# Two-layer relational graph attention network with residual and layer norm

A Trainium2 kernel in raw Bass, and a series of changes to it. Each change is traced through the code, then its result is given.

The kernel packs edges into a dense count tensor `Ct` per relation, and transposes the node features into `xT` through PSUM, one bank per batch, with `x_tr` and `xt_ready` pairing tensor and scalar engine. Each layer then transforms the features per relation, stages the rows in `stg1` or `stg2`, stores them to DRAM and streams them back through a ring of five SBUF buffers. Attention weights are built as exponentials on the scalar engine, masked by `Ct` on the vector engine and multiplied with the ring rows on the tensor engine. One SBUF arena is cut several times, so buffers of different phases share bytes. All ordering across engines and DMAs is by explicit semaphore counts; each DMA adds 16.

## The inputs

The reference program's inputs, by name, type and shape:

~~~text
x: float32 [1250, 768]
src: int32 [40000]
dst: int32 [40000]
edge_type_3: int32 [40000]
L0_gnn_W1: float32 [3, 768, 768]
L0_gnn_q1: float32 [768, 4]
L0_gnn_k1: float32 [768, 4]
L0_gnn_b1: float32 [768]
L0_gnn_W2: float32 [3, 768, 768]
L0_gnn_q2: float32 [768, 1]
L0_gnn_k2: float32 [768, 1]
L0_gnn_b2: float32 [768]
~~~

## The kernel

This version passes the check below. Parts that the changes do not touch are left out, as marked.

~~~python
from contextlib import ExitStack
import concourse.bass as bass
from concourse import mybir
P = 128
F32 = mybir.dt.float32
F32R = mybir.dt.float32r
BF16 = mybir.dt.bfloat16
I32 = mybir.dt.int32
U32 = mybir.dt.uint32
U16 = mybir.dt.uint16
ALU = mybir.AluOpType
ACT = mybir.ActivationFunctionType
AX = mybir.AxisListType.X
SLOPE = 0.2
Z_EPS = 1e-16
LN_EPS = 1e-5
BIG = 1e30
CODE_DST = 8192
CODE_TYPE = 2048
WIN = 8
RUN = 3
GRAN = 32
def rgat(nc, x, src, dst, etype, W1, q1, k1, b1, W2, q2, k2, b2, out):
    N, F = x.shape
    E = src.shape[0]
    R = W1.shape[0]
    H = q1.shape[1]
    HD = F // H
    KT = F // P
    NT = (N + P - 1) // P
    NP = NT * P
    TAIL = N - (NT - 1) * P
    RS = R * NT
    HP = H // 2
    QC = 2 * R * H
    QC2 = 2 * R
    HF = F // 2
    EP = 125
    EC = E // EP
    NW = NP // WIN
    SW = NW // 2
    WM = RS * WIN
    RUNL = RUN * P
    NROW = E // GRAN
    PADL = RUNL
    XB = 2 * (HD + 1)
    DH = NP // 2
    DT = NT // 2
    XW = F + 2
    assert EP * EC == E and R == 3 and H == 4 and WM * 2 <= 512 and NW <= 2 * P and HD * 2 == HF
    code_d = nc.dram_tensor("code_d", [E + PADL], F32).ap()
    runs_d = nc.dram_tensor("runs_d", [NROW, RUNL], F32).ap()
    xr_d = nc.dram_tensor("xr_d", [RS, 2, P, XB], F32).ap()
    xr2_d = nc.dram_tensor("xr2_d", [RS, P, XW], F32).ap()
    ab_d = nc.dram_tensor("ab_d", [QC, NP], F32).ap()
    ab2_d = nc.dram_tensor("ab2_d", [QC2, NP], F32).ap()
    with ExitStack() as ctx:
        def sb(name, shape, dt=F32):
            return ctx.enter_context(nc.sbuf_tensor(name, shape, dt))
        def sem(name):
            return ctx.enter_context(nc.semaphore(name))
# ... lines 62 to 87 left out
        ARENA = 22432
        ar = sb("arena", [P, ARENA])
        arena_at = nc.sbuf_base - ARENA * 4
        ps = [ctx.enter_context(nc.psum_tensor(f"ps{i}", [P, 512], F32)) for i in range(8)]
        def cut(at, n):
            assert at + n <= ARENA, (at, n)
            return ar[:, at:at + n]
        WS = KT * F
        wslot = [cut(i * WS, WS).rearrange("p (k f) -> p k f", k=KT) for i in range(2)]
        pos = [2 * WS]
        def take(n):
            pos[0] += n
            return cut(pos[0] - n, n)
# ... lines 101 to 104 left out
        NE = 2 * RUN * SW
# ... lines 106 to 110 left out
        G = take(NW)
# ... lines 112 to 114 left out
        NOH = 4 * RUN
# ... lines 116 to 123 left out
        WT = [s[:, 0:F] for s in stg]
        stg1 = [s.rearrange("p (a c) -> p a c", a=2) for s in stg]
        pos[0] = 0
        NX = 5
# ... lines 128 to 130 left out
        hst = take(DT * HF).rearrange("p (t f) -> p t f", t=DT)
        hmn = take(DT * HF).rearrange("p (t f) -> p t f", t=DT)
        abr_at = pos[0]
        abr = take(R * 4 * DH).rearrange("p (r c d) -> p r c d", r=R, c=4)
        def take_r(name, n):
            pos[0] += -pos[0] % 8
            take(n)
            return nc.alloc_sbuf_tensor_at(name, [P, n], F32R, offset=arena_at + (pos[0] - n) * 4)
        WH = KT * HF
        w2raw = cut(abr_at, WH)
        pos[0] = abr_at + WH
        w2_hi, w2_lo = [take_r("w2_hi0", WH)], [take_r("w2_lo0", WH)]
        stg2_at = ARENA - 2 * (HF + 2)
        assert pos[0] <= stg2_at
        stg2 = [cut(stg2_at + i * (HF + 2), HF + 2) for i in range(2)]
        pos[0] = 0
        w2_hi.append(take_r("w2_hi1", WH))
        w2_lo.append(take_r("w2_lo1", WH))
        xt_hi = [take_r(f"xt_hi{i}", F) for i in range(2)]
        xt_lo = [take_r(f"xt_lo{i}", F) for i in range(2)]
        Mk2 = take(R * NP).rearrange("p (h d) -> p h d", h=R)
        cneg2 = [take(NP // 2).bitcast(BF16) for _ in range(2)]
        assert pos[0] <= abr_at
        pos[0] = 0
        GT = 4
        ost = take(GT * F).rearrange("p (t f) -> p t f", t=GT)
        xres = take(GT * F).rearrange("p (t f) -> p t f", t=GT)
        g1 = [take(512) for _ in range(2)]
        g2 = [take(512) for _ in range(2)]
        g_hi = [take_r(f"g_hi{i}", 512) for i in range(2)]
        g_lo = [take_r(f"g_lo{i}", 512) for i in range(2)]
        x_hi = [take_r(f"x_hi{i}", XW + XW % 8) for i in range(2)]
        x_lo = [take_r(f"x_lo{i}", XW + XW % 8) for i in range(2)]
        st6 = take(GT * 12).rearrange("p (t s) -> p t s", t=GT)
        mv = take(GT * 2).rearrange("p (t s) -> p t s", t=GT)
        assert pos[0] <= abr_at
        pos[0] = abr_at
        ab2r = take(R * 2 * 512).rearrange("p (r c d) -> p r c d", r=R, c=2)
        x2ring = [take(XW) for _ in range(NX)]
        assert pos[0] <= stg2_at
        names = """edges_in x_in qv_in bias_in consts x_zero code_ready pad_ready code_out runs_out ranks row_ready
        rows_in off_ready runs_in run_tr ed_ready flag_sum flag_tot flag_ready x_tr xt_ready wt_tr wt_ready wq_done
        wq_ready qk_done qk_ready oh c_done c_ready fb_built fb_used fb_done fb_free fb_c fb_evac
        t_done t_evac ones_in mk_step mk_cneg mk_ready mk_tr mk_red ab_ready ab_tr ab_rows ab_out
        e_ready e_max e2_free a_ready a_used g_done h_sum h_max o_sum h_lin h_exp h_ready h_tr ht_ready ht_free
        o_var o_std o_ready o_out chain pool_ready x_hi_ready x2_free xb_ready o_norm x_rest w2_in w2_hi_ready w2_ready
        xt_hi_ready xt_lo_ready""".split()
        S = {n: sem(n) for n in names}
        w_in = [sem(f"w_in{i}") for i in range(2)]
        xr_out = [sem(f"xr_out{i}") for i in range(2)]
        xr_in = [sem(f"xr_in{i}") for i in range(NX)]
        ab_in = [sem(f"ab_in{i}") for i in range(R)]
        xres_in = sem("xres_in")
        class Layer:
            pass
        def layer(H, qv, wqk, qk, ks, mk, mx, ab, C, abd, n):
            v = Layer()
            v.H, v.qv, v.wqk, v.qk, v.ks, v.mk, v.mx, v.ab, v.C, v.abd, v.n = H, qv, wqk, qk, ks, mk, mx, ab, C, abd, n
            v.units = [[(r, h) for h in range(H)] for r in range(R)] if H > 1 else [[(r, 0) for r in range(R)]]
            return v
# ... lines 191 to 194 left out
        WOFF = [0, 3, 6]
        NU = 2 * RS
        W2_AT = [3, 5]
        MK2_AT, AB2_AT = 47, 54
        GROUPS = [(0, 4), (4, 7), (7, 10)]
        BASE = [0, 0, 6]
        NG1 = 4
        NST = NG1 * RS
        RING = NX
        PAIRS = NW // 2
        LOGITS_AT = R * KT + 2
        T_AT = LOGITS_AT + NT
        MAX_AT = 8
        AB_AT = 12
        MK_AT = 5
        HT_AT = [0, 3, 6]
        HT_OUT_AT = [4, 7, 9]
        XG = 4
        NB_X = 3 * KT
        def bank1(g, i):
            return ps[(DT * g + i) % 8]
        def ht_banks(g):
            return bank1(g + 1, DT), bank1(g + 1, DT + 1)
        def bank2(g, i, b):
            return ps[(BASE[g] + 2 * i + b) % 8]
        def group1(g):
            return g % 2, g // 2
        def store_out(sp, g):
            t0, t1 = GROUPS[g]
            for t in range(t0, t1):
                m = TAIL if t == NT - 1 else P
                sp.wait_ge(S["o_ready"], t + 1)
                sp.dma_start(out[t * P:t * P + m, :], ost[0:m, t - t0, :]).then_inc(S["o_out"], 16)
        def weights(n):
            return wslot[n % 2]
        def landed(n):
            return w_in[n % 2], 16 * (n // 2 + 1)
        def used(n):
            lay, r = n // 6, n % 3
            if n % 6 < 3:
                return S["wq_done"], (lay * R + r + 1) * KT
            return S["t_done"], (lay * R + r + 1) * NT
        block = ctx.enter_context(nc.Block())
        @block.sync
        def _(sp):
            for t, a in ((dsti, dst), (srci, src), (eti, etype)):
                sp.dma_start(t[0:EP, :], a.rearrange("(p c) -> p c", p=EP)).then_inc(S["edges_in"], 16)
            for q, k, t in ((q1, k1, qv1), (q2, k2, qv2)):
                h = t.shape[2] // 2
                sp.dma_start(t[:, :, 0:h], q.rearrange("(k p) h -> p k h", p=P), allow_slow_non_contiguous=True).then_inc(S["qv_in"], 16)
                sp.dma_start(t[:, :, h:2 * h], k.rearrange("(k p) h -> p k h", p=P), allow_slow_non_contiguous=True).then_inc(S["qv_in"], 16)
            sp.wait_ge(S["code_ready"], 1)
            sp.dma_start(code_d[0:E].rearrange("(p c) -> p c", p=EP), code[0:EP, :]).then_inc(S["code_out"], 16)
            sp.dma_start(code_d[E:E + PADL].rearrange("(a c) -> a c", a=1), f1[0:1, 0:PADL]).then_inc(S["code_out"], 16)
            sp.wait_ge(S["code_out"], 32)
            every = bass.AP(code_d.tensor, 0, [[GRAN, NROW], [1, RUNL]])
            sp.dma_start(runs_d[:, :], every).then_inc(S["runs_out"], 16)
            sp.wait_ge(S["x_zero"], 1)
            sp.wait_ge(S["rows_in"], 32)
            sp.dma_start(x_sb[:, 0:XG, :], x[0:XG * P, :].rearrange("(t p) f -> p t f", p=P)).then_inc(S["x_in"], 16)
            sp.wait_ge(S["runs_in"], 32)
            sp.dma_start(x_sb[:, XG:NT - 1, :], x[XG * P:(NT - 1) * P, :].rearrange("(t p) f -> p t f", p=P)).then_inc(S["x_rest"], 16)
            sp.dma_start(x_sb[0:TAIL, NT - 1, :], x[(NT - 1) * P:N, :]).then_inc(S["x_rest"], 16)
            def load_w(n):
                if n >= 2:
                    sp.wait_ge(*used(n - 2))
                w = (W1, W1, W2)[n // 3][n % 3]
                sp.dma_start(weights(n), w.rearrange("(k p) f -> p k f", p=P)).then_inc(w_in[n % 2], 16)
            def load_w2(h):
                if h:
                    sp.wait_ge(S["w2_ready"], 2 * h)
                w = W2[h // 2].rearrange("(k p) f -> p k f", p=P)[:, :, (h % 2) * HF:(h % 2 + 1) * HF]
                sp.dma_start(w2raw.rearrange("p (k f) -> p k f", k=KT), w).then_inc(S["w2_in"], 16)
            load_w(0)
            load_w(1)
# ... lines 270 to 273 left out
            for n in range(RS):
                sp.wait_ge(S["t_evac"], n + 1)
                sp.dma_start(xr_d[n].rearrange("a p c -> p a c"), stg1[n % 2]).then_inc(xr_out[n % 2], 16)
                if n % NT == NT - 1:
                    load_w(5 + n // NT)
            def ab_store(lay):
                sp.wait_ge(S["ab_rows"], lay.n + 1)
                sp.dma_start(lay.abd[:, :], lay.rows[0:lay.C, :]).then_inc(S["ab_out"], 16)
                sp.wait_ge(S["ab_out"], 16 * (lay.n + 1))
            load_w(8)
            ab_store(L1)
            for i in range(2):
                sp.wait_ge(xr_out[i], 16 * RS // 2)
            def load_ab1(g, r):
                hp, dh = group1(g)
                c = r * 8 + hp * 4
                sp.dma_start(abr[:, r, :, :], ab_d[c:c + 4, dh * DH:(dh + 1) * DH].partition_broadcast(P)).then_inc(ab_in[r], 16)
# ... lines 291 to 294 left out
            for g in range(NG1):
                hp, dh = group1(g)
                for r in range(R):
                    with sp.Fori(0, NT // NX) as j:
                        for i in range(NX):
                            sp.wait_ge(S["a_used"], j * NX + ((g * R + r) * NT + i + 1))
                            sp.dma_start(xring[i], xr_d[bass.ds(j * NX + (r * NT + i), 1), hp].squeeze(0)).then_inc(xr_in[i], 16)
                    sp.wait_ge(S["e_ready"], (g * R + r + 1) * NT)
                    if g + 1 < NG1:
# ... lines 304 to 306 left out
            def load_ab2(g, r):
                t0, t1 = GROUPS[g]
                w = (t1 - t0) * P
                sp.dma_start(ab2r[:, r, :, 0:w], ab2_d[r * 2:r * 2 + 2, t0 * P:t1 * P].partition_broadcast(P)).then_inc(ab_in[r], 16)
            load_w2(1)
            for u in range(NU):
                n, b = u // (2 * NT) * NT + u % NT, u // NT % 2
                sp.wait_ge(S["t_evac"], RS + u + 1)
                w = HF + 2 - 2 * b
                sp.dma_start(xr2_d[n][:, b * (HF + 2):b * (HF + 2) + w], stg2[u % 2][:, 0:w]).then_inc(xr_out[u % 2], 16)
                if u % NT == W2_AT[-1] + 1 and u // NT + 2 < 2 * R:
                    load_w2(u // NT + 2)
                if u == AB2_AT + 1:
                    ab_store(L2)
                    for r in range(R):
                        load_ab2(0, r)
                if u == NU - 4:
                    for i in range(2):
                        sp.wait_ge(xr_out[i], 16 * (RS // 2 + NT))
                    for i in range(NX):
                        sp.dma_start(x2ring[i], xr2_d[i]).then_inc(xr_in[i], 16)
            def load_x(g):
                for t in range(*GROUPS[g]):
                    m = TAIL if t == NT - 1 else P
                    sp.dma_start(xres[0:m, t - GROUPS[g][0], :], x[t * P:t * P + m, :]).then_inc(xres_in, 16)
            for g, (t0, t1) in enumerate(GROUPS):
                for r in range(R):
                    if (g, r) == (0, 1):
                        for i in range(2):
                            sp.wait_ge(xr_out[i], 16 * (RS // 2 + NU // 2))
                    with sp.Fori(1 if (g, r) == (0, 0) else 0, NT // NX) as j:
                        for i in range(NX):
                            sp.wait_ge(S["x2_free"], j * NX + ((g * R + r) * NT + i + 1))
                            sp.dma_start(x2ring[i], xr2_d[bass.ds(j * NX + (r * NT + i), 1)].squeeze(0)).then_inc(xr_in[i], 16)
                    if g + 1 < len(GROUPS):
                        sp.wait_ge(S["e_ready"], NST + (g * R + r + 1) * NT)
                        load_ab2(g + 1, r)
                    if r == 0:
                        if g:
                            sp.wait_ge(S["o_sum"], t0)
                        else:
                            sp.wait_ge(S["t_done"], RS + NU)
                        load_x(g)
                    if r == 1 and g:
                        store_out(sp, g - 1)
            store_out(sp, len(GROUPS) - 1)
            sp.wait_ge(S["o_out"], 16 * NT)
        @block.gpsimd
        def _(pool):
            nc.gpsimd.memset(ident[:, :], 0.0).then_inc(S["pool_ready"], 1)
            pool.wait_ge(S["pool_ready"], 1)
            io = dict(allow_small_or_imprecise_dtypes=True)
            nc.gpsimd.affine_select(out=ident[:, :], in_=ident[:, :], compare_op=ALU.not_equal, fill=1.0,
                                    base=0, pattern=[[-1, P]], channel_multiplier=1).then_inc(S["consts"], 1)
            nc.gpsimd.iota(wrow, [[1, NW]], base=0, channel_multiplier=0, **io).then_inc(S["consts"], 1)
            nc.gpsimd.iota(small[:, 0:2], [[SW, 2]], base=0, channel_multiplier=1, **io).then_inc(S["consts"], 1)
            nc.gpsimd.memset(onesf[:, :], 1.0).then_inc(S["consts"], 1)
            nc.gpsimd.iota(wid, [[SW, 2], [0, RUN], [1, SW]], base=0, channel_multiplier=0, **io).then_inc(S["consts"], 1)
            nc.gpsimd.iota(i_m[:, :], [[1, WM]], base=0, channel_multiplier=0, **io).then_inc(S["consts"], 1)
            nc.gpsimd.iota(i_s[:, :], [[1, P]], base=0, channel_multiplier=0, **io).then_inc(S["consts"], 1)
            nc.gpsimd.memset(zm[:, :], 0.0).then_inc(S["consts"], 1)
            pool.wait_ge(S["code_out"], 32)
            pool.wait_ge(S["row_ready"], 1)
            for s in range(2):
                nc.gpsimd.indirect_dma_start(rowb[0:SW, s, :], None, code_d[0:E].rearrange("(p c) -> p c", c=EC),
                                             bass.IndirectOffsetOnAxis(smalli[0:SW, s:s + 1], 0)).then_inc(S["rows_in"], 16)
            pool.wait_ge(S["off_ready"], 1)
            pool.wait_ge(S["runs_out"], 16)
            for s in range(2):
                nc.gpsimd.indirect_dma_start(runb[0:SW, s, :], None, runs_d[:, :],
                                             bass.IndirectOffsetOnAxis(smalli[0:SW, 2 + s:3 + s], 0)).then_inc(S["runs_in"], 16)
            pool.wait_ge(S["wq_done"], R * KT)
            for s in range(2):
                nc.gpsimd.memset(stg1[s].rearrange("p a (h c) -> p a h c", h=2)[:, :, :, HD], 1.0).then_inc(S["ones_in"], 1)
            for g in range(NG1 - 1):
                pool.wait_ge(S["h_sum"], DT * (g + 1))
                nc.gpsimd.tensor_scalar(hmn, hst, 0.0, None, ALU.min).then_inc(S["h_lin"], 1)
                nc.gpsimd.tensor_scalar(hst, hst, 0.0, -1.0, ALU.max, ALU.add).then_inc(S["h_max"], 1)
                pool.wait_ge(S["h_max"], g + 1)
                pool.wait_ge(S["h_exp"], g + 1)
                nc.gpsimd.tensor_tensor(hst, hst, hmn, ALU.add).then_inc(S["h_ready"], 1)
            pool.wait_ge(S["h_tr"], 3 * NG1)
            for s in range(2):
                nc.gpsimd.memset(stg2[s][:, HF:HF + 2], 1.0).then_inc(S["ones_in"], 1)
            pool.wait_ge(S["bias_in"], 32)
            for g, (t0, t1) in enumerate(GROUPS):
                pool.wait_ge(xres_in, 16 * t1)
                for t in range(t0, t1):
                    m = TAIL if t == NT - 1 else P
                    nc.gpsimd.tensor_tensor(xres[0:m, t - t0, :], xres[0:m, t - t0, :], b2b[0:m, :], ALU.add).then_inc(S["xb_ready"], 1)
        @block.scalar
        def _(act):
            copy = ACT.Copy
            n = 0
            for t0 in range(0, NT, XG):
                for kt in range(KT):
                    w = min(XG, NT - t0) * P
                    act.wait_ge(S["x_tr"], n + 1)
                    nc.scalar.activation(xT[:, kt, t0 * P:t0 * P + w], ps[n % 2][:, 0:w], copy).then_inc(S["xt_ready"], 1)
                    n += 1
            def wq_out(lay, i):
                act.wait_ge(S["wq_done"], lay.n * R * KT + i + 1)
                r, kt = i // KT, i % KT
                o = lay.wqk[:, kt, :].rearrange("p (a r h) -> p a r h", a=2, r=R)[:, :, r, :]
                nc.scalar.activation(o, ps[6 + i % 2][:, 0:2 * lay.H].rearrange("p (a h) -> p a h", a=2), copy).then_inc(S["wq_ready"], 1)
            def wt_out(lay, i):
                act.wait_ge(S["wt_tr"], lay.n * R * KT + i + 1)
                if i >= 2:
                    act.wait_ge(S["wq_done"], lay.n * R * KT + i - 1)
                for b in range(2):
                    last = nc.scalar.activation(WT[i % 2][:, b * HF:(b + 1) * HF], ps[2 + 2 * (i % 2) + b][:, 0:HF], copy)
                last.then_inc(S["wt_ready"], 1)
            def logits(lay):
                act.wait_ge(S["qk_done"], (lay.n + 1) * NT)
                v = ps[6][:, 0:NT * lay.C].rearrange("p (t c) -> p t c", t=NT)
                nc.scalar.activation(lay.qk[:, :, :], v, copy)
                nc.scalar.activation(lay.ks[:, :, :], v[:, :, lay.C // 2:], copy, scale=SLOPE).then_inc(S["qk_ready"], 1)
            def transform_out(n):
                if n == 0:
                    act.wait_ge(S["ones_in"], 2)
                act.wait_ge(S["t_done"], n + 1)
                if n >= 2:
                    act.wait_ge(xr_out[n % 2], 16 * (n // 2))
                for b in range(2):
                    o = stg1[n % 2][:, b, :].rearrange("p (h c) -> p h c", h=2)[:, :, 0:HD]
                    last = nc.scalar.activation(o, ps[2 + 2 * (n % 2) + b][:, 0:HF].rearrange("p (h c) -> p h c", h=2), copy)
                last.then_inc(S["t_evac"], 1)
# ... lines 434 to 449 left out
            def ab_rows(lay):
                act.wait_ge(S["ab_tr"], lay.n + 1)
                for b in range(3):
                    w = min(512, NP - 512 * b)
                    last = nc.scalar.activation(lay.rows[0:lay.C, b * 512:b * 512 + w], ps[(0, 1, 6)[b]][0:lay.C, 0:w], copy)
                last.then_inc(S["ab_rows"], 1)
            for n in range((PAIRS - 1 - T_AT) // KT, RS):
                transform_out(n)
            for i in range(2):
                act.wait_ge(xr_out[i], 16 * RS // 2)
            for i in range(R * KT + 1):
                if i < R * KT:
# ... lines 462 to 466 left out
            def ht_out(g, c):
                hp, dh = group1(g)
                a, b = ht_banks(g)
                act.wait_ge(S["h_tr"], 3 * g + c + 1)
                nc.scalar.activation(xT[:, hp * 3 + c, dh * DH:dh * DH + 512], a[:, :], copy)
                nc.scalar.activation(xT[:, hp * 3 + c, dh * DH + 512:(dh + 1) * DH], b[:, 0:DH - 512], copy).then_inc(S["ht_ready"], 1)
            def exp_min(g):
                act.wait_ge(S["h_lin"], g + 1)
                nc.scalar.activation(hmn, hmn, ACT.Exp).then_inc(S["h_exp"], 1)
# ... lines 476 to 492 left out
            def w2_upper(h, i):
                o = slice(i * WH // 2, (i + 1) * WH // 2)
                act.wait_ge(S["w2_in"], 16 * (h + 1))
                if h >= 2:
                    act.wait_ge(S["t_done"], RS + (h - 1) * NT)
                nc.scalar.activation(w2_hi[h % 2][:, o], w2raw[:, o], copy).then_inc(S["w2_hi_ready"], 1)
            def xt_upper(u):
                if u >= 2:
                    act.wait_ge(S["t_done"], RS + u - 1)
                t = u % NT
                nc.scalar.activation(xt_hi[u % 2][:, :].rearrange("p (k s) -> p k s", k=KT), xT[:, :, t * P:(t + 1) * P], copy).then_inc(S["xt_hi_ready"], 1)
            def unit_out(u):
                act.wait_ge(S["t_done"], RS + u + 1)
                if u == 0:
                    act.wait_ge(S["ones_in"], 4)
                if u >= 2:
                    act.wait_ge(xr_out[u % 2], 16 * (RS // 2 + u // 2))
                nc.scalar.activation(stg2[u % 2][:, 0:HF], ps[2 + u % 2][:, 0:HF], copy).then_inc(S["t_evac"], 1)
            for i in range(2):
                w2_upper(0, i)
# ... lines 513 to 531 left out
            def deviations(g, i0, i1):
                act.wait_ge(S["o_var"], GROUPS[g][0] + i1)
                nc.scalar.activation(mv[:, i0:i1, 1], mv[:, i0:i1, 1], ACT.Sqrt).then_inc(S["o_std"], i1 - i0)
            def normalise(g, i):
                t = GROUPS[g][0] + i
                act.wait_ge(S["o_norm"], t + 1)
                nc.scalar.activation(ost[:, i, :], ost[:, i, :], ACT.Identity, bias=mv[:, i, 0:1], scale=mv[:, i, 1:2]).then_inc(S["o_ready"], 1)
            for g, (t0, t1) in enumerate(GROUPS):
                w = (t1 - t0) * P
                for r in range(R):
                    act.wait_ge(ab_in[r], 16 * (NG1 + g + 1))
                    for t in range(NT):
# ... lines 544 to 546 left out
                        nc.scalar.activation(g2[t % 2][:, 0:w], ab2r[:, r, 1, 0:w], ACT.Exp, bias=ks2[:, t, r:r + 1]).then_inc(S["e_ready"], 1)
                        act.wait_ge(xr_in[t % NX], 16 * (step // NX + 1))
                        act.wait_ge(S["a_used"], RING + step - 1)
                        nc.scalar.activation(x_hi[t % 2][:, 0:XW], x2ring[t % NX], copy).then_inc(S["x_hi_ready"], 1)
                        if (r, t) == (1, 0) and g:
                            deviations(g - 1, 0, GROUPS[g - 1][1] - GROUPS[g - 1][0])
# ... lines 553 to 556 left out
                deviations(g, i, i + 1)
                if i:
                    normalise(g, i - 1)
            normalise(g, n - 1)
        @block.tensor
        def _(pe):
            mm = nc.tensor.matmul
            pe.wait_ge(S["consts"], 8)
            pe.wait_ge(S["ranks"], 1)
            for s in range(2):
                last = mm(ps[7][0:SW, s:s + 1], G[0:EP, s * SW:(s + 1) * SW], onesf[0:EP, 0:1], start=True, stop=True)
            last.then_inc(S["ranks"], 1)
            n = 0
            for t0 in range(0, NT, XG):
                if t0 == 0:
                    pe.wait_ge(S["x_in"], 16)
                if t0 == XG:
                    pe.wait_ge(S["runs_in"], 32)
                    for s in range(2):
                        for t in range(RUN):
                            c = (s * RUN + t) * SW
                            last = nc.tensor.transpose(ps[7][:, c:c + SW], runb[0:SW, s, t * P:(t + 1) * P], ident[0:SW, 0:SW])
                    last.then_inc(S["run_tr"], 1)
                    pe.wait_ge(S["x_rest"], 32)
                for kt in range(KT):
                    if n >= 2:
                        pe.wait_ge(S["xt_ready"], n - 1)
                    for t in range(t0, min(t0 + XG, NT)):
                        last = nc.tensor.transpose(ps[n % 2][:, (t - t0) * P:(t - t0 + 1) * P], x_sb[:, t, kt * P:(kt + 1) * P], ident[:, :])
                    last.then_inc(S["x_tr"], 1)
                    n += 1
            def wt_transposes(lay, i):
                r, kt = i // KT, i % KT
                n = WOFF[2 * lay.n] + r
                if kt == 0:
                    pe.wait_ge(*landed(n))
                if i >= 2:
                    pe.wait_ge(S["wt_ready"], lay.n * R * KT + i - 1)
                elif lay is L2:
                    pe.wait_ge(S["t_evac"], RS)
# ... lines 597 to 613 left out
            def logits(lay, t):
                if t == 0:
                    pe.wait_ge(S["wq_ready"], (lay.n + 1) * R * KT)
                for kt in range(KT):
                    last = mm(ps[6][:, t * lay.C:(t + 1) * lay.C], xT[:, kt, t * P:(t + 1) * P], lay.wqk[:, kt, :],
                              start=kt == 0, stop=kt == KT - 1)
                last.then_inc(S["qk_done"], 1)
            def transform_tile(r, t, kt):
                i = r * NT + t
                if kt == 0:
# ... lines 624 to 634 left out
            def transform(r, t0=0):
                for t in range(t0, NT):
                    for kt in range(KT):
                        transform_tile(r, t, kt)
            def unit(u):
                h = u // NT
                if u % NT == 0:
                    pe.wait_ge(S["w2_ready"], 2 * (h + 1))
                pe.wait_ge(S["xt_lo_ready"], u + 1)
                if u >= 2:
                    pe.wait_ge(S["t_evac"], RS + u - 1)
                for kt in range(KT):
                    for n, (a, w) in enumerate(((xt_hi, w2_hi), (xt_hi, w2_lo), (xt_lo, w2_hi))):
                        last = mm(ps[2 + u % 2][:, 0:HF], a[u % 2][:, kt * P:(kt + 1) * P], w[h % 2][:, kt * HF:(kt + 1) * HF],
                                  start=kt == 0 and n == 0, stop=kt == KT - 1 and n == 2)
                last.then_inc(S["t_done"], 1)
            pe.wait_ge(S["flag_sum"], 1)
            mm(ps[7][0:1, 0:1], small[:, 8:9], onesf[:, 0:1], start=True, stop=True).then_inc(S["flag_tot"], 1)
            pe.sem_inc(S["c_done"], 2)
            pe.wait_ge(S["xt_ready"], NB_X)
            for pair in range(PAIRS):
                h = pair % 2
                pe.wait_ge(S["oh"], pair + 1)
                pe.wait_ge(S["c_ready"], pair + 1)
                for c in range(2):
                    for t in range(RUN):
                        n = (h * 2 + c) * RUN + t
                        last = mm(ps[h][:, c * WM:(c + 1) * WM], ohs[n], ohm[n], start=t == 0, stop=t == RUN - 1)
                last.then_inc(S["c_done"], 1)
# ... lines 664 to 686 left out
            def mk_transpose(lay, u, t):
                u0 = u if lay is L1 else R
                if t == 0:
                    pe.wait_ge(S["mk_step"], (u + 1) * NT * H if lay is L1 else RS * (H + 1))
                i = u0 * NT + t
                if i >= 2:
                    pe.wait_ge(S["mk_red"], i - 1)
                for c in range(len(lay.units[u])):
                    last = nc.tensor.transpose(ps[6 + i % 2][:, c * P:(c + 1) * P], lay.M[u0 % 2][:, c, t * P:(t + 1) * P], ident[:, :])
                last.then_inc(S["mk_tr"], 1)
            def mk_transposes(lay, u):
                for t in range(NT):
                    mk_transpose(lay, u, t)
            def ab_transposes(lay, wq):
                pe.wait_ge(S["ab_ready"], lay.n + 1)
                pe.wait_ge(S["wq_ready"], wq)
                for t in range(NT):
                    last = nc.tensor.transpose(ps[(0, 1, 6)[t // 4]][0:lay.C, (t % 4) * P:(t % 4 + 1) * P], lay.ab[:, t, :], ident[:, :])
                last.then_inc(S["ab_tr"], 1)
# ... lines 706 to 730 left out
            def h_transposes(g, c):
                a, b = ht_banks(g)
                pe.wait_ge(S["h_ready"], g + 1 + (c if g == NG1 - 1 else 0))
                if 3 * g + c:
                    pe.wait_ge(S["ht_ready"], 3 * g + c)
                for t in range(DT):
                    last = nc.tensor.transpose((a, b)[t // 4][:, (t % 4) * P:(t % 4 + 1) * P], hst[:, t, c * P:(c + 1) * P], ident[:, :])
                last.then_inc(S["h_tr"], 1)
# ... lines 739 to 741 left out
            for g in range(NG1):
# ... lines 743 to 748 left out
                def step(r, t):
                    pe.wait_ge(S["a_ready"], r * NT + (g * RS + t + 1))
                    pe.wait_ge(xr_in[t % NX], r * (16 * NT // NX) + 16 * (g * RS // NX + t // NX + 1))
                    for h in range(2):
                        for i in range(DT):
                            o = h * (HD + 1)
                            last = mm(bank1(g, i)[:, o:o + HD + 1], e1[t % 5][:, h, i * P:(i + 1) * P], xring[t % NX][:, o:o + HD + 1],
                                      start=False, stop=True, skip_group_check=True)
                    last.then_inc(S["a_used"], 1)
# ... lines 758 to 776 left out
            pe.wait_ge(S["ab_rows"], 2)
            pe.wait_ge(S["t_evac"], RS + NU)
            for g, (t0, t1) in enumerate(GROUPS):
                for i in range(t1 - t0):
                    if g:
                        pe.wait_ge(S["o_sum"], GROUPS[g - 1][0] + (i + 1 if g == 1 else max(i, 1)))
                    for b in range(2):
                        mm(bank2(g, i, b)[:, 0:HF + 2], zm[:, 0:P], zm[:, 0:HF + 2], start=True, stop=False, skip_group_check=True)
# ... lines 785 to 795 left out
        def _(dve):
            V = nc.vector
            links = [0]
            def link(ins):
                links[0] += 1
                ins.then_inc(S["chain"], 1)
                dve.wait_ge(S["chain"], links[0])
            V.memset(x_sb[:, NT - 1, :], 0.0).then_inc(S["x_zero"], 1)
            V.memset(f1[0:1, 0:PADL], float(2047 * CODE_DST)).then_inc(S["chain"], 1)
            links[0] += 1
            dve.wait_ge(S["edges_in"], 48)
# ... lines 807 to 814 left out
            link(V.tensor_scalar(small[0:SW, 4:6], ps[7][0:SW, 0:2], -1.0, 0.0, ALU.add, ALU.max))
            V.tensor_copy(smalli[0:SW, 0:2], small[0:SW, 4:6]).then_inc(S["row_ready"], 1)
            dve.wait_ge(S["rows_in"], 32)
            for s in range(2):
                link(V.tensor_scalar(tmpf[0:SW, :], rowb[0:SW, s, :], small[0:SW, 2 + s:3 + s], 0.0, ALU.is_lt, ALU.add,
# ... lines 820 to 822 left out
            link(V.tensor_copy(smalli[0:SW, 2:4], small[0:SW, 10:12]))
            V.tensor_scalar(smalli[0:SW, 2:4], smalli[0:SW, 2:4], GRAN.bit_length() - 1, None, ALU.logical_shift_right).then_inc(S["off_ready"], 1)
            def unpack(codes, p, n, dsth, dstl, rs, t0, t1, slo_o):
                link(V.tensor_scalar(t0, codes, P - 1, None, ALU.bitwise_and))
                link(V.tensor_copy(slo_o, t0))
                link(V.tensor_scalar(t0, codes, 7, 63, ALU.logical_shift_right, ALU.bitwise_and))
                link(V.tensor_scalar(t1, codes, 11, 3, ALU.logical_shift_right, ALU.bitwise_and))
                link(V.scalar_tensor_tensor(rs, t1, float(NT - 16), t0, ALU.mult, ALU.add))
                link(V.tensor_scalar(t0, codes, 13, WIN - 1, ALU.logical_shift_right, ALU.bitwise_and))
                link(V.scalar_tensor_tensor(rs, rs, float(WIN), t0, ALU.mult, ALU.add))
                link(V.tensor_scalar(t0, codes, 16, None, ALU.logical_shift_right))
                link(V.tensor_copy(dsth, t0))
            dve.wait_ge(S["run_tr"], 1)
            link(V.tensor_copy(edi, ps[7][:, 0:NE]))
            unpack(edi, P, NE, f0, None, f1, u0, u1, slo)
# ... lines 838 to 844 left out
            with dve.Fori(0, 2) as s:
                with dve.Fori(0, SW // 4) as j:
                    for h in range(2):
                        dve.wait_ge(S["c_done"], s * (SW // 2) + j * 2 + (h + 1))
                        w = slo_w[:, bass.ds(s * SW + j * 4 + h * 2, 2), :]
                        V.tensor_tensor(oh_s[:, h * 2 * RUN:(h + 1) * 2 * RUN, :].rearrange("p (c t) s -> p c t s", c=2),
# ... lines 851 to 891 left out
                def mask(i):
                    if i >= 2:
                        dve.wait_ge(S["mk_step"], ends[i - 2])
                    V.tensor_scalar(lay.cneg[i % 2], Ct[:, i % RS, :], 0.0, -BIG, ALU.is_equal, ALU.mult).then_inc(S["mk_cneg"], 1)
# ... lines 896 to 916 left out
            def reduce(lay, u, t):
                u0 = u if lay is L1 else R
                n = len(lay.units[u])
                i = u0 * NT + t
                dve.wait_ge(S["mk_tr"], i + 1)
                o = lay.mk[:, t, u, :] if lay is L1 else lay.mk[:, t, :, 0]
                V.reduce_max(o, ps[6 + i % 2][:, 0:n * P].rearrange("p (c s) -> p c s", c=n), AX).then_inc(S["mk_red"], 1)
            def shifts(lay):
                dve.wait_ge(S["mk_red"], (R if lay is L1 else R + 1) * NT)
                H_ = lay.H
                q = lay.qk[:, :, 0:R * H_].rearrange("p t (r h) -> p t r h", r=R)
# ... lines 928 to 958 left out
            def attention1(g, r, t):
                hp, dh = group1(g)
                step = r * NT + (g * RS + t)
                dve.wait_ge(S["e_ready"], step + 1)
                V.tensor_tensor(e1[t % 5], e1[t % 5], e2[t % 2], ALU.max).then_inc(S["e2_free"], 1)
                dve.wait_ge(S["e2_free"], step + 3)
                cc = Ct[:, r * NT + t, dh * DH:(dh + 1) * DH].unsqueeze(1) if isinstance(r, int) else \
                    Ct[:, bass.ds(r * NT + t, 1), dh * DH:(dh + 1) * DH]
                V.scalar_tensor_tensor(e1[t % 5], e1[t % 5], 1.0, cc.broadcast_to([P, 2, DH]), ALU.min, ALU.mult).then_inc(S["a_ready"], 1)
            def rows1(g):
                hp, dh = group1(g)
# ... lines 970 to 991 left out
            def w2_lower(h, i):
                o = slice(i * WH // 2, (i + 1) * WH // 2)
                dve.wait_ge(S["w2_hi_ready"], 2 * h + i + 1)
                V.tensor_tensor(w2_lo[h % 2][:, o], w2raw[:, o], w2_hi[h % 2][:, o], ALU.subtract).then_inc(S["w2_ready"], 1)
            def xt_lower(u):
                t = u % NT
                dve.wait_ge(S["xt_hi_ready"], u + 1)
                k6 = dict(k=KT)
                V.tensor_tensor(xt_lo[u % 2][:, :].rearrange("p (k s) -> p k s", **k6), xT[:, :, t * P:(t + 1) * P],
                                xt_hi[u % 2][:, :].rearrange("p (k s) -> p k s", **k6), ALU.subtract).then_inc(S["xt_lo_ready"], 1)
# ... lines 1002 to 1005 left out
            for c in range(3):
                o = slice(c * P, (c + 1) * P)
                V.tensor_scalar(hmn[:, :, o], hst[:, :, o], 0.0, None, ALU.min).then_inc(S["h_lin"], 1)
            for c in range(3):
                o = slice(c * P, (c + 1) * P)
# ... lines 1011 to 1017 left out
            def mask2(i):
                if i >= 2:
                    dve.wait_ge(S["mk_step"], RS * H + i - 1)
                V.tensor_scalar(cneg2[i % 2], Ct[:, i, :], 0.0, -BIG, ALU.is_equal, ALU.mult).then_inc(S["mk_cneg"], 1)
# ... lines 1022 to 1048 left out
            def attention2(g, r, t):
# ... lines 1050 to 1058 left out
                hi, lo = g_hi[t % 2][:, 0:w], g_lo[t % 2][:, 0:w]
                V.tensor_copy(hi, v).then_inc(S["chain"], 1)
                links[0] += 1
                dve.wait_ge(S["x_hi_ready"], step - NST + 1)
                V.tensor_tensor(x_lo[t % 2][:, 0:XW], x2ring[t % NX], x_hi[t % 2][:, 0:XW], ALU.subtract).then_inc(S["x2_free"], 1)
                dve.wait_ge(S["chain"], links[0])
                V.tensor_tensor(lo, v, hi, ALU.subtract).then_inc(S["e2_free"], 1)
                dve.wait_ge(S["e2_free"], step + 3)
                dve.sem_inc(S["a_ready"], 1)
            z2 = small[:, 16:16 + GT]
            def rows2(g):
                t0, t1 = GROUPS[g]
                dve.wait_ge(S["a_used"], RING + NST + (g + 1) * RS)
                if g:
                    dve.wait_ge(S["o_out"], 16 * t0)
                for i in range(t1 - t0):
                    last = V.tensor_scalar(z2[:, i:i + 1], bank2(g, i, 0)[:, HF:HF + 1], Z_EPS, None, ALU.add)
                link(last)
                link(V.reciprocal(z2[:, 0:t1 - t0], z2[:, 0:t1 - t0]))
                for i in range(t1 - t0):
                    k = TAIL if t0 + i == NT - 1 else P
                    dve.wait_ge(S["xb_ready"], t0 + i + 1)
                    for b in range(2):
                        last = V.scalar_tensor_tensor(ost[0:k, i, b * HF:(b + 1) * HF], bank2(g, i, b)[0:k, 0:HF], z2[0:k, i:i + 1],
# ... lines 1083 to 1088 left out
            def statistics(g, i0, i1):
                dve.wait_ge(S["o_sum"], GROUPS[g][0] + i1)
                for i in range(i0, i1):
                    for b in range(2):
                        last = V.bn_stats(st6[:, i, b * 6:(b + 1) * 6], ost[:, i, b * HF:(b + 1) * HF])
                link(last)
                for i in range(i0, i1):
                    last = V.bn_aggr(mv[:, i, :], st6[:, i, :])
                link(last)
                V.tensor_scalar(mv[:, i0:i1, 1], mv[:, i0:i1, 1], LN_EPS, None, ALU.add).then_inc(S["o_var"], i1 - i0)
            def scales(g, i0, i1):
                dve.wait_ge(S["o_std"], GROUPS[g][0] + i1)
                link(V.reciprocal(mv[:, i0:i1, 1], mv[:, i0:i1, 1]))
                V.scalar_tensor_tensor(mv[:, i0:i1, 0], mv[:, i0:i1, 0], -1.0, mv[:, i0:i1, 1], ALU.mult, ALU.mult).then_inc(S["o_norm"], i1 - i0)
# ... lines 1103 to 1118 left out
_INS = ["x", "src", "dst", "edge_type_3", "L0_gnn_W1", "L0_gnn_q1", "L0_gnn_k1", "L0_gnn_b1",
        "L0_gnn_W2", "L0_gnn_q2", "L0_gnn_k2", "L0_gnn_b2"]
def kernel(**inputs):
# ... lines 1122 to 1127 left out
    for name in _INS:
        a = _np.ascontiguousarray(inputs[name])
        arrays[f"in_{name}"] = a
        args.append(nc.dram_tensor(f"in_{name}", a.shape, _mybir.dt.from_np(a.dtype), kind="ExternalInput").ap())
    out = nc.dram_tensor("out", inputs["x"].shape, _mybir.dt.float32, kind="ExternalOutput").ap()
# ... lines 1133 to 1136 left out
~~~

## The check

Each version is built for the chip and then run in the instruction-level simulator with its race detector on. The run must end, and the outputs must be finite and agree with the reference within bounds. A version can fail by a data race (a PSUM bank conflict among them), a semaphore race, a deadlock, NaN or inf, wrong values, a read of memory that it has not written, or a refusal by the build. The simulator fills memory that was never written with NaN and refuses most reads of bytes that still belong to an earlier tile.

## Change 1, to the kernel above

~~~diff
--- before.py
+++ after.py
@@ -398,9 +398,9 @@
         def _(act):
             copy = ACT.Copy
             n = 0
-            for t0 in range(0, NT, XG):
-                for kt in range(KT):
-                    w = min(XG, NT - t0) * P
+            for kt in range(KT):
+                for t0 in range(0, NT, 4):
+                    w = min(4, NT - t0) * P
                     act.wait_ge(S["x_tr"], n + 1)
                     nc.scalar.activation(xT[:, kt, t0 * P:t0 * P + w], ps[n % 2][:, 0:w], copy).then_inc(S["xt_ready"], 1)
                     n += 1
~~~

The change reorders the scalar engine's xT copy loop so that kt is the outer loop and t0 the inner one, with XG written as 4. Two things are to be checked: whether the n-th copy's kt and t0 match the transposes the tensor engine put n-th into ps[n % 2], and whether each copy's width w covers only columns those transposes wrote.

The tensor engine still runs `for t0 in range(0, NT, XG):` outside and `for kt in range(KT):` inside, with `NT` = 10, `KT` = 6 and `XG` = 4. Its batch n holds kt = n % 6 and t0 = 4·(n // 6). The new scalar loop gives copy n the values kt = n // 3 and t0 = 4·(n % 3). Copy n is paired with batch n by `act.wait_ge(S["x_tr"], n + 1)` and the bank index `n % 2`. Batch 1 puts nodes 0 to 511 of feature block 1 into `ps[1]`; copy 1 writes them to `xT[:, 0, 512:1024]`, the place of nodes 512 to 1023 of block 0. Only n = 0 and n = 17 agree.

Batches 12 to 17 have t0 = 8 and write two tiles, 256 columns. Copy 12 has kt = 4 and t0 = 0, so w = 512, and columns 256 to 511 of `ps[0]` are left over from batch 10. Copy 2 has w = 256 and drops half of batch 2.

Both loops make 18 trips, so every wait is met and every byte read was written. `logits` then multiplies a scrambled `xT` by `lay.wqk`, and the output values are wrong.

Verdict: it gives wrong values.

Result: the version gave wrong values.

~~~text
output 0 (1250, 768): relative error 9.152e-01 (under 2e-2 is asked for); farthest at (460, 62): -2.9880294799804688 for 2.04933500289917
~~~

## Change 2, to the kernel above

~~~diff
--- before.py
+++ after.py
@@ -140,9 +140,6 @@
         w2raw = cut(abr_at, WH)
         pos[0] = abr_at + WH
         w2_hi, w2_lo = [take_r("w2_hi0", WH)], [take_r("w2_lo0", WH)]
-        stg2_at = ARENA - 2 * (HF + 2)
-        assert pos[0] <= stg2_at
-        stg2 = [cut(stg2_at + i * (HF + 2), HF + 2) for i in range(2)]
         pos[0] = 0
         w2_hi.append(take_r("w2_hi1", WH))
         w2_lo.append(take_r("w2_lo1", WH))
@@ -150,6 +147,7 @@
         xt_lo = [take_r(f"xt_lo{i}", F) for i in range(2)]
         Mk2 = take(R * NP).rearrange("p (h d) -> p h d", h=R)
         cneg2 = [take(NP // 2).bitcast(BF16) for _ in range(2)]
+        stg2 = [take(HF + 2) for _ in range(2)]
         assert pos[0] <= abr_at
         pos[0] = 0
         GT = 4
@@ -167,7 +165,6 @@
         pos[0] = abr_at
         ab2r = take(R * 2 * 512).rearrange("p (r c d) -> p r c d", r=R, c=2)
         x2ring = [take(XW) for _ in range(NX)]
-        assert pos[0] <= stg2_at
         names = """edges_in x_in qv_in bias_in consts x_zero code_ready pad_ready code_out runs_out ranks row_ready
         rows_in off_ready runs_in run_tr ed_ready flag_sum flag_tot flag_ready x_tr xt_ready wt_tr wt_ready wq_done
         wq_ready qk_done qk_ready oh c_done c_ready fb_built fb_used fb_done fb_free fb_c fb_evac
@@ -209,7 +206,6 @@
         MK_AT = 5
         HT_AT = [0, 3, 6]
         HT_OUT_AT = [4, 7, 9]
-        XG = 4
         NB_X = 3 * KT
         def bank1(g, i):
             return ps[(DT * g + i) % 8]
@@ -250,11 +246,8 @@
             every = bass.AP(code_d.tensor, 0, [[GRAN, NROW], [1, RUNL]])
             sp.dma_start(runs_d[:, :], every).then_inc(S["runs_out"], 16)
             sp.wait_ge(S["x_zero"], 1)
-            sp.wait_ge(S["rows_in"], 32)
-            sp.dma_start(x_sb[:, 0:XG, :], x[0:XG * P, :].rearrange("(t p) f -> p t f", p=P)).then_inc(S["x_in"], 16)
-            sp.wait_ge(S["runs_in"], 32)
-            sp.dma_start(x_sb[:, XG:NT - 1, :], x[XG * P:(NT - 1) * P, :].rearrange("(t p) f -> p t f", p=P)).then_inc(S["x_rest"], 16)
-            sp.dma_start(x_sb[0:TAIL, NT - 1, :], x[(NT - 1) * P:N, :]).then_inc(S["x_rest"], 16)
+            sp.dma_start(x_sb[:, 0:NT - 1, :], x[0:(NT - 1) * P, :].rearrange("(t p) f -> p t f", p=P)).then_inc(S["x_in"], 16)
+            sp.dma_start(x_sb[0:TAIL, NT - 1, :], x[(NT - 1) * P:N, :]).then_inc(S["x_in"], 16)
             def load_w(n):
                 if n >= 2:
                     sp.wait_ge(*used(n - 2))
@@ -320,21 +313,15 @@
                     ab_store(L2)
                     for r in range(R):
                         load_ab2(0, r)
-                if u == NU - 4:
-                    for i in range(2):
-                        sp.wait_ge(xr_out[i], 16 * (RS // 2 + NT))
-                    for i in range(NX):
-                        sp.dma_start(x2ring[i], xr2_d[i]).then_inc(xr_in[i], 16)
+            for i in range(2):
+                sp.wait_ge(xr_out[i], 16 * (RS // 2 + NU // 2))
             def load_x(g):
                 for t in range(*GROUPS[g]):
                     m = TAIL if t == NT - 1 else P
                     sp.dma_start(xres[0:m, t - GROUPS[g][0], :], x[t * P:t * P + m, :]).then_inc(xres_in, 16)
             for g, (t0, t1) in enumerate(GROUPS):
                 for r in range(R):
-                    if (g, r) == (0, 1):
-                        for i in range(2):
-                            sp.wait_ge(xr_out[i], 16 * (RS // 2 + NU // 2))
-                    with sp.Fori(1 if (g, r) == (0, 0) else 0, NT // NX) as j:
+                    with sp.Fori(0, NT // NX) as j:
                         for i in range(NX):
                             sp.wait_ge(S["x2_free"], j * NX + ((g * R + r) * NT + i + 1))
                             sp.dma_start(x2ring[i], xr2_d[bass.ds(j * NX + (r * NT + i), 1)].squeeze(0)).then_inc(xr_in[i], 16)
@@ -398,9 +385,9 @@
         def _(act):
             copy = ACT.Copy
             n = 0
-            for t0 in range(0, NT, XG):
-                for kt in range(KT):
-                    w = min(XG, NT - t0) * P
+            for kt in range(KT):
+                for t0 in range(0, NT, 4):
+                    w = min(4, NT - t0) * P
                     act.wait_ge(S["x_tr"], n + 1)
                     nc.scalar.activation(xT[:, kt, t0 * P:t0 * P + w], ps[n % 2][:, 0:w], copy).then_inc(S["xt_ready"], 1)
                     n += 1
@@ -566,22 +553,13 @@
             for s in range(2):
                 last = mm(ps[7][0:SW, s:s + 1], G[0:EP, s * SW:(s + 1) * SW], onesf[0:EP, 0:1], start=True, stop=True)
             last.then_inc(S["ranks"], 1)
+            pe.wait_ge(S["x_in"], 32)
             n = 0
-            for t0 in range(0, NT, XG):
-                if t0 == 0:
-                    pe.wait_ge(S["x_in"], 16)
-                if t0 == XG:
-                    pe.wait_ge(S["runs_in"], 32)
-                    for s in range(2):
-                        for t in range(RUN):
-                            c = (s * RUN + t) * SW
-                            last = nc.tensor.transpose(ps[7][:, c:c + SW], runb[0:SW, s, t * P:(t + 1) * P], ident[0:SW, 0:SW])
-                    last.then_inc(S["run_tr"], 1)
-                    pe.wait_ge(S["x_rest"], 32)
-                for kt in range(KT):
+            for kt in range(KT):
+                for t0 in range(0, NT, 4):
                     if n >= 2:
                         pe.wait_ge(S["xt_ready"], n - 1)
-                    for t in range(t0, min(t0 + XG, NT)):
+                    for t in range(t0, min(t0 + 4, NT)):
                         last = nc.tensor.transpose(ps[n % 2][:, (t - t0) * P:(t - t0 + 1) * P], x_sb[:, t, kt * P:(kt + 1) * P], ident[:, :])
                     last.then_inc(S["x_tr"], 1)
                     n += 1
@@ -648,6 +626,12 @@
                         last = mm(ps[2 + u % 2][:, 0:HF], a[u % 2][:, kt * P:(kt + 1) * P], w[h % 2][:, kt * HF:(kt + 1) * HF],
                                   start=kt == 0 and n == 0, stop=kt == KT - 1 and n == 2)
                 last.then_inc(S["t_done"], 1)
+            pe.wait_ge(S["runs_in"], 32)
+            for s in range(2):
+                for t in range(RUN):
+                    c = (s * RUN + t) * SW
+                    last = nc.tensor.transpose(ps[7][:, c:c + SW], runb[0:SW, s, t * P:(t + 1) * P], ident[0:SW, 0:SW])
+            last.then_inc(S["run_tr"], 1)
             pe.wait_ge(S["flag_sum"], 1)
             mm(ps[7][0:1, 0:1], small[:, 8:9], onesf[:, 0:1], start=True, stop=True).then_inc(S["flag_tot"], 1)
             pe.sem_inc(S["c_done"], 2)
~~~

The change loads x earlier under x_in, walks kt outermost in its transposes and copies, moves the runb transposes after them, places stg2 after cneg2, and drops the early x2ring loads. Two things are to be checked: whether every stg2 store finishes before x_lo, st6 or mv reuses its bytes, and whether both loops visit kt and t0 in the same order.

In floats, `stg2` now takes 12800 to 13572 of the arena. `x_lo[1]` takes 12568 to 13340, and `st6` and `mv` end at 13396. `stg2` may also share bytes with `hst` and `hmn`, which end at `abr_at`; Pool's memset of `stg2` waits for `h_tr` 12, after all transposes have read the finished sums, and `unit_out(0)` waits for `ones_in` 4 after that memset. Each `xr_out[i]` counts 15 stores from `stg1` and 30 from `stg2`, 45 · 16 = 720. After the unit loop SP waits for `16 * (RS // 2 + NU // 2)` = 720 on both, before any `x2ring` load. The Trainium skill's DMA page says the full count means all data has landed, so every store has read its source. The `x_lo` subtraction waits for `x_hi_ready`. That copy waits for `xr_in` at 400 on step 120, and layer one's 24 loads per slot give 384, so an `x2ring` load comes first. `statistics` reads the `ost` that `rows2` writes after group 0's thirty steps, so `st6` and `mv` follow too.

Both loops now run kt outside and t0 = 0, 4, 8 inside, so n = 3·kt + t0 / 4 on both engines. Batches write 4, 4 and 2 tiles; w is 512, 512 and 256. From n = 2 on, batch n waits for `xt_ready` n - 1, raised by copy n - 2, which frees its bank, and 18 copies meet `NB_X`.

Verdict: it passes the check.

Result: the version passed the check.

## Change 3, to the kernel above

This one passes the check and is taken as given; later changes start from it.

~~~diff
--- before.py
+++ after.py
@@ -167,7 +167,6 @@
         pos[0] = abr_at
         ab2r = take(R * 2 * 512).rearrange("p (r c d) -> p r c d", r=R, c=2)
         x2ring = [take(XW) for _ in range(NX)]
-        assert pos[0] <= stg2_at
         names = """edges_in x_in qv_in bias_in consts x_zero code_ready pad_ready code_out runs_out ranks row_ready
         rows_in off_ready runs_in run_tr ed_ready flag_sum flag_tot flag_ready x_tr xt_ready wt_tr wt_ready wq_done
         wq_ready qk_done qk_ready oh c_done c_ready fb_built fb_used fb_done fb_free fb_c fb_evac
~~~

## Change 4, on top of change 3

~~~diff
--- before.py
+++ after.py
@@ -140,9 +140,6 @@
         w2raw = cut(abr_at, WH)
         pos[0] = abr_at + WH
         w2_hi, w2_lo = [take_r("w2_hi0", WH)], [take_r("w2_lo0", WH)]
-        stg2_at = ARENA - 2 * (HF + 2)
-        assert pos[0] <= stg2_at
-        stg2 = [cut(stg2_at + i * (HF + 2), HF + 2) for i in range(2)]
         pos[0] = 0
         w2_hi.append(take_r("w2_hi1", WH))
         w2_lo.append(take_r("w2_lo1", WH))
@@ -150,6 +147,7 @@
         xt_lo = [take_r(f"xt_lo{i}", F) for i in range(2)]
         Mk2 = take(R * NP).rearrange("p (h d) -> p h d", h=R)
         cneg2 = [take(NP // 2).bitcast(BF16) for _ in range(2)]
+        stg2 = [take(HF + 2) for _ in range(2)]
         assert pos[0] <= abr_at
         pos[0] = 0
         GT = 4
~~~

The change moves stg2 from the end of the arena to the space after cneg2, below abr_at, and deletes stg2_at with its assertion. Two things are to be checked: whether hst and hmn are finished with the bytes of stg2 before its first write, and whether the last stores from stg2 complete before x_lo, st6 or mv is written over them.

`hst` and `hmn` fill the 3840 floats below `abr_at`, and `stg2` now lies at 12800 to 13572. Its first write is Pool's memset of `stg2[s][:, HF:HF + 2]`, behind `pool.wait_ge(S["h_tr"], 3 * NG1)`. Count 12 means all transposes have read the finished sums in `hst`, and `unit_out(0)` waits for `ones_in` 4 after that memset. This side is ordered.

`x_lo[1]` occupies 12568 to 13340, over all of `stg2[0]`. Unit 58 is the last to use `stg2[0]`; its store brings `xr_out[0]` to 45 · 16 = 720. `unit_out(58)` waited for 704, which covers unit 56. SP waits for 720 only at `(g, r) == (0, 1)`, after a `Fori` that needs `x2_free` 6 to 10, raised by the `x_lo` subtractions themselves.

The subtraction for t = 1 needs `x_hi_ready` 2, whose copy needs `xr_in[1]` at 400. The early load at `u == NU - 4` supplies that after waiting for `xr_out` 400, and SP issues it before store 58. The tensor engine's `t_evac` wait covers the copy into `stg2`, not the store. So the vector engine writes `x_lo[1]` unordered with the DMA still reading `stg2[0]`: a data race.

Verdict: it fails with a data race.

Result: the version failed with a data race.

~~~text
RaceCondition: Single-core race (core 0)
WRITE(x_lo1_64) without proper synchronization with prior op READ(arena) that updates xr_out0 to 720, but this WRITE only waited on xr_out0 >= 704. The prior op is SDMA packets on HWDGE queue of SP (qSPDynamicHW) engines 0,1,2,3,4,5,6,7,8,9,10,11,12,13,14,15 (#260 on engine 0).
Prior Instruction I-1071 :  SP DMACopy wait:S[t_evac]>=89 out=[dt.float32@xr2_d_set+2760066:[[770, 128], [1, 384]]] in=[dt.float32@arena_set+12800:[[22432, 128], [1, 384]]] queue=qSPDynamicHW mode=Copy oob_is_err=True cce_op=AluOpType.bypass single_packet=False ant_dge_precooked=True  update:S[xr_out0]+=16
[cut]
~~~
